# A change to a kernel

A Trainium2 kernel in raw Bass. Each change is traced through the code before it is run; then its result is given, and at the end why.

## The inputs

From the reference program:

~~~python
kernel_name = 'mk_prb_d1_jaxref_r8_417d11'
~~~

The reference program's inputs, by name, type and shape:

~~~text
L0_attn_x: float32 [32, 256, 128]
L0_attn_Wq: float32 [1024, 128]
L0_attn_Wk: float32 [1024, 128]
L0_attn_Wv: float32 [1024, 128]
L0_attn_Wg: float32 [8, 128]
L0_attn_bg: float32 [8]
L0_attn_Wdl: float32 [96, 128]
L0_attn_Lparam: float32 [8, 12]
L0_attn_Wo: float32 [128, 1024]
L0_attn_ln_g: float32 [128]
L0_attn_ln_b: float32 [128]
L0_ffn_rms_w: float32 [128]
L0_ffn_gate_w: float32 [8, 128]
L0_ffn_W1: float32 [8, 128, 512]
L0_ffn_b1: float32 [8, 512]
L0_ffn_W2: float32 [8, 512, 128]
L0_ffn_b2: float32 [8, 128]
~~~

## The kernel

This version passes the check below. Parts that the changes do not touch are left out, as marked.

~~~python
from contextlib import ExitStack
import concourse.bass as bass
import numpy as np
from concourse import mybir
ALU = mybir.AluOpType
ACT = mybir.ActivationFunctionType
F32 = mybir.dt.float32
F32R = mybir.dt.float32r
I32 = mybir.dt.int32
U32 = mybir.dt.uint32
BF16 = mybir.dt.bfloat16
AX_X = mybir.AxisListType.X
P = 128
NB, T, D = 32, 256, 128
H = 8
LV = 9
TW = 4
NP3 = 3
HG = 4
VR = NP3 * TW * LV
CR = NP3 * HG * LV
KR = VR + TW
LW = T - TW + P
NT = NB * T // P
E, F = 8, 512
FT = F // P
# ... lines 27 to 29 left out
VC = H * LV
# ... lines 31 to 36 left out
ST = NT + E
GRP = 4
NG = NT // GRP
CONSTS = 8
NS = 4
def bf16_bits(a):
    return (np.ascontiguousarray(a, np.float32).view(np.uint32) >> 16).astype(np.uint16)
def level_constants():
    d = np.arange(TW)[:, None] - (np.arange(LW)[None, :] - (T - TW))
    lvl = np.where(d <= 0, 0, np.floor(np.log2(np.maximum(d, 1))).astype(int) + 1)
    m = np.zeros((KR, LW), np.float32)
    for p in range(NP3):
# ... lines 49 to 52 left out
    own = np.zeros((VR, T), np.float32)
    for r in range(VR):
        own[r] = np.arange(T) % TW == (r // LV) % TW
    causal = np.zeros((TW, H, T), np.float32)
    for q in range(TW):
        causal[q, :, q::TW] = BIG
    rep = np.zeros((CR, HG, VR), np.float32)
    for p in range(NP3):
        for h in range(HG):
            for q in range(TW):
                for l in range(LV):
                    rep[(p * HG + h) * LV + l, h, (p * TW + q) * LV + l] = 1
    return {
        "c_level": bf16_bits(m), "c_own": own, "c_causal": bf16_bits(causal.reshape(TW, H * T)),
# ... lines 67 to 73 stand in the diff
    ctx = ExitStack()
    with ctx:
        def sb(name, shape, dt=F32):
            return ctx.enter_context(nc.sbuf_tensor(name, shape, dt))
        def psum(name, shape):
            return ctx.enter_context(nc.psum_tensor(name, shape, F32))
        def sem(name):
            return ctx.enter_context(nc.semaphore(name))
        level = sb("level", [KR, LW], BF16)
        own = sb("own", [VR, T])
        rep = sb("rep", [CR, HG, VR], BF16)
        ident = sb("ident", [P, P])
        before = sb("before", [P, P], BF16)
        allones = sb("allones", [P, P], BF16)
# ... lines 88 to 94 stand in the diff
        idle0 = sb("idle0", [1, 1])
        idle = sb("idle", [1, 1])
        wlog = sb("wlog", [P, 2 * VC])
        wlog_p = sb("wlog_p", [P, 2, 2 * VC], F32R)
        zbias = sb("zbias", [VC, 2])
        lng = sb("lng", [P, D])
        lnb = sb("lnb", [P, D])
        wstage = sb("wstage", [P, 4, H * D])
        w1 = wstage[:].rearrange("p a b -> p (a b)").rearrange("p (e f) -> p e f", e=E)
        w2 = sb("w2", [P, E, FT, D])
        m_p = sb("m_p", [P, 2, H, D], F32R)
# ... lines 106 to 112 stand in the diff
        dev = sb("dev", [P, NT])
        lnv = sb("lnv", [P, NT])
        rstd = sb("rstd", [P, NT])
        msq = sb("msq", [P, NT])
# ... lines 117 to 123 stand in the diff
        slotst = sb("slotst", [P, 4], U32)
        got = sb("got", [P, 4, D])
        base = sb("base", [P, 2, 4, D])
        xnb = sb("xnb", [P, 2, D])
        xT_p = sb("xT_p", [P, 2, 2, T], F32R)
# ... lines 129 to 137 left out
        p3 = sb("p3", [VC, NP3, T], BF16)
# ... lines 139 to 148 left out
        y = sb("y", [P, 2, D])
        eflat = expo[:].rearrange("p k h t -> p (k h t)")
        aflat = att[:].rearrange("p k h t -> p (k h t)")
        squares = eflat
        stageT = [aflat[:, 512 * k:512 * k + 512] for k in range(2)]
# ... lines 154 to 167 stand in the diff
        sc = psum("sc", [P, 2, 4, P])
        acc = psum("acc", [P, 4, D])
        arg_bank = [arg[:, k].rearrange("p h t -> p (h t)") for k in range(2)]
        ybank = [acc[:, 2, :], misc[:, 2, 0:D]]
        def staggered(stages, eng):
            low, high = -3, ST + 1
            start, end = NS, (ST - NS) // NS * NS
            def step(k, q, static):
                for off, stage_ in stages:
                    if not static or 0 <= k + off < ST:
                        stage_(k + off, (q + off) % NS)
            for k in range(low, start):
                step(k, k % NS, True)
            with eng.Fori(start // NS, end // NS) as i:
                for q in range(NS):
                    step(NS * i + q, q, False)
            for k in range(end, high):
                step(k, k % NS, True)
        def rounds_of(b):
            if b is None:
                return PREPARE
            if isinstance(b, int) and b == NB - 1:
                return [r for r in BESIDE if r[0] == "U"]
            if isinstance(b, int) and b == NB - 2:
# ... lines 192 to 195 left out
        def count_before(b, full, prepare, short):
            if b is None:
                return 0
            return full * b + (prepare - (short if isinstance(b, int) and b == NB - 1 else 0))
# ... lines 200 to 203 left out
        def bank(b, r):
            shift = 2 if isinstance(b, int) and b == NB - 1 else 0
            return rounds_of(b).index(r) % BANKS if b is None else (len(PREPARE) - shift + rounds_of(b).index(r)) % BANKS
        assert len(BESIDE) % BANKS == 0
        w_in = sem("w_in")
        gate_in = sem("gate_in")
        wlog_in = sem("wlog_in")
        w2_in = sem("w2_in")
        wstage_in = sem("wstage_in")
        base_in0 = sem("base_in0")
        base_in1 = sem("base_in1")
# ... lines 215 to 221 stand in the diff
        ssq_done = sem("ssq_done")
        rstd_step = sem("rstd_step")
        rstd_done = sem("rstd_done")
        xn_done = sem("xn_done")
        rr_step = sem("rr_step")
# ... lines 227 to 243 left out
        w1_ready = sem("w1_ready")
# ... lines 245 to 265 left out
        orstd_done = sem("orstd_done")
        y_done = sem("y_done")
        y_step = sem("y_step")
        scored = sem("scored")
        res_done = sem("res_done")
# ... lines 271 to 283 stand in the diff
        row_out = [sem(f"row_out{q}") for q in range(4)]
        xs_in = [sem(f"xs_in{q}") for q in range(NS)]
        y_out = [sem(f"y_out{q}") for q in range(NS)]
        got_in = [sem(f"got_in{q}") for q in range(4)]
        base_in, base_out = [base_in0, base_in1], [base_out0, base_out1]
        x_dram = a["x"].rearrange("(n p) d -> p n d", p=P)
        out_dram = out.rearrange("(n p) d -> p n d", p=P)
        rows_dram = nc.dram_tensor("rows_by_slot", (ST * P, XW), F32, kind="Internal").ap()
        y_dram = nc.dram_tensor("y_by_slot", (ST * P, D), F32, kind="Internal").ap()
# ... lines 293 to 298 left out
        def _(sp):
            def chunk(c):
                sp.dma_start(xn_all[:, c * XC:(c + 1) * XC, 0:D], x_dram[:, c * XC:(c + 1) * XC, :]).then_inc(x_in[c], 16)
            def flat(t):
                names = " ".join("abcd"[:len(t.shape) - 1])
                return t[:] if len(t.shape) == 2 else t[:].rearrange(f"p {names} -> p ({names})")
            chunk(0)
            chunk(1)
            for dst, name in ((ident, "c_ident"), (gate, "gate"), (rmsw, "rmsw")):
                sp.dma_start(dst[:], a[name]).then_inc(gate_in, 16)
            sp.dma_start(wstage[:], a["w4"].rearrange("k p d -> p k d")).then_inc(wstage_in, 16)
            for dst, name in ((wlog, "wlog"), (zbias, "zbias")):
# ... lines 311 to 319 stand in the diff
            sp.dma_start(flat(w2), a["w2"]).then_inc(w2_in, 16)
            def load_base(b, k, half):
                for n in range(2):
                    if half and n == 1:
                        sp.dma_start(base[:, k, 2:4, :], out_dram[:, bass.ds(2 * b - NB, 2), :]).then_inc(base_in[k], 16)
                    elif half:
                        sp.dma_start(base[:, k, 0:2, :], x_dram[:, bass.ds(2 * b, 2), :]).then_inc(base_in[k], 16)
                    else:
                        sp.dma_start(base[:, k, n:n + 1, :], x_dram[:, bass.ds(2 * b + n, 1), :]).then_inc(base_in[k], 16)
            def store(b, i, k, half):
                if half:
                    sp.wait_ge(res_done, 2 * b - (NB - 2))
                    sp.dma_start(out_dram[:, bass.ds(2 * b, 2), :], base[:, k, 0:2, :]).then_inc(base_out[k], 16)
                    sp.dma_start(out_dram[:, bass.ds(2 * b - NB, 2), :], base[:, k, 2:4, :]).then_inc(base_out[k], 16)
                else:
                    sp.wait_ge(y_step, 3 * b + 3)
                    for n in range(2):
                        sp.dma_start(out_dram[:, bass.ds(2 * b + n, 1), :], base[:, k, n:n + 1, :]).then_inc(base_out[k], 16)
                sp.wait_ge(base_out[k], 32 * i + 32)
            def value_rows(c):
                for p in range(NP3):
                    sp.wait_ge(part_step, 5 * c + (2, 4, 5)[p])
                    for g in range(2):
                        n = HG * LV
                        sp.dma_start(vparts[p * n:(p + 1) * n, g, :], p3[g * n:(g + 1) * n, p, :]).then_inc(vrows, 16)
            load_base(0, 0, False)
            load_base(1, 1, False)
            sp.wait_ge(mn_full, 4)
            sp.dma_start(flat(wstage), a["w1"]).then_inc(w1_in, 16)
            sp.wait_ge(zero_set, 1)
            sp.dma_start(rows_tiles, rowst[:, 0:1, :].broadcast_to([P, ST, XW])).then_inc(zeroed, 16)
# ... lines 351 to 357 left out
            with sp.Fori(1, HALF // 2 - 1) as i:
# ... lines 359 to 362 left out
            for q in range(4):
                sp.wait_ge(row_out[q], 16 * HALF)
            sp.wait_ge(av_done, 3 * HALF)
            for q in range(NS):
                sp.dma_start(xs[:, q, :], rows_tiles[:, q, :]).then_inc(xs_in[q], 16)
            for q in range(NS):
                sp.wait_ge(xf_done, q + 1)
                sp.dma_start(xs[:, q, :], rows_tiles[:, NS + q, :]).then_inc(xs_in[q], 16)
            def exchange(k, q, last):
                sp.wait_ge(yx_done, k + 1)
                sp.dma_start(y_tiles[:, bass.ds(k, 1), :], yb[:, q:q + 1, :]).then_inc(y_out[q], 16)
                if not last:
                    sp.wait_ge(xf_done, k + (NS + 1))
                    sp.dma_start(xs[:, q:q + 1, :], rows_tiles[:, bass.ds(k + 2 * NS, 1), :]).then_inc(xs_in[q], 16)
            with sp.Fori(0, ST // NS - 2) as i:
                for q in range(NS):
                    exchange(NS * i + q, q, False)
            for k in range(ST - 2 * NS, ST):
                exchange(k, k % NS, True)
            body(HALF, HALF // 2, 0, False, True)
            body(HALF + 1, HALF // 2, 1, True, True)
            with sp.Fori(HALF // 2 + 1, NB // 2 - 1) as i:
# ... lines 385 to 390 left out
        def _(pe):
            def three_passes(dst, lhs, rhs):
                nc.tensor.matmul(dst, lhs(0), rhs(0), start=True, stop=False)
                nc.tensor.matmul(dst, lhs(0), rhs(1), start=False, stop=False)
                return nc.tensor.matmul(dst, lhs(1), rhs(0), start=False, stop=True)
            def mn_products():
                pe.wait_ge(wstage_in, 16)
                for k in range(4):
                    src = 2 * (k // 2)
                    for q in range(4):
                        h = 4 * (k % 2) + q
                        dst = (sc[:, k % 2] if k < 2 else misc[:, k - 1, :].rearrange("p (h d) -> p h d", d=D))[:, q]
                        mm = nc.tensor.matmul(dst, wstage[:, src, h * D:(h + 1) * D], wstage[:, src + 1, h * D:(h + 1) * D],
                                              start=True, stop=True)
                    mm.then_inc(mn_full, 1)
            def router(c):
                groups = range(c * NG // 4, (c + 1) * NG // 4)
                pe.wait_ge(xn_done, c + 1)
                for j in groups:
                    for n in range(GRP):
                        mm = nc.tensor.transpose(arg_bank[j % 2][:, n * P:(n + 1) * P], xn_all[:, j * GRP + n, 0:D], ident[:])
                    mm.then_inc(turned, 1)
# ... lines 413 to 415 left out
            def logit_group(j):
                pe.wait_ge(unturned, j + 1)
                for n in range(GRP):
                    at = (j * GRP + n) * E
                    mm = nc.tensor.matmul(acc[:].rearrange("p a d -> p (a d)")[:, at:at + E], stageT[j % 2][:, n * P:(n + 1) * P], gate[:],
                                          start=True, stop=True, skip_group_check=True)
                mm.then_inc(logit_full, 1)
            def ranks():
                pe.wait_ge(onehot_done, 1)
                nc.tensor.matmul(arg_bank[0], before[:], onehot, start=True, stop=True)
                nc.tensor.matmul(arg_bank[1], allones[:], onehot, start=True, stop=True).then_inc(rank_full, 1)
# ... lines 427 to 429 left out
            def r_turn(b, r, c):
                pe.wait_ge(xnb_done, c + 1)
                free_bank(b, r)
                for n in range(2):
                    mm = nc.tensor.transpose(misc[:, bank(b, r), n * P:(n + 1) * P], xnb[:, n], ident[:])
                mm.then_inc(misc_full, 1)
            def r_logits(b, r, k, turn):
                pe.wait_ge(misc_used, nth(b, turn) + 1)
                free_bank(b, r)
                for g in range(2):
                    mm = three_passes(misc[0:VC, bank(b, r), g * T:(g + 1) * T], lambda p: wlog_p[:, p, g * VC:(g + 1) * VC],
                                      lambda p: xT_p[:, k, p, :])
                mm.then_inc(misc_full, 1)
            def r_z(b, k, part):
                for n in part:
                    r = f"Z{n}"
                    free_bank(b, r)
                    for q in range(2):
                        mm = three_passes(misc[:, bank(b, r), q * T:(q + 1) * T], lambda p: m_p[:, p, 2 * n + q, :],
                                          lambda p: xT_p[:, k, p, :])
                    mm.then_inc(misc_full, 1)
            def r_u(b, k, part):
                for n in part:
# ... lines 453 to 455 left out
                    three_passes(misc[:, bank(b, r), :], lambda p: xT_p[:, k, p, ks * P:(ks + 1) * P],
                                 lambda p: n_p[:, p, half * 512:(half + 1) * 512]).then_inc(misc_full, 1)
            def r_gt(b, c):
                pe.wait_ge(scan_done, c + 1)
                free_bank(b, "GT")
                for n in range(2):
                    mm = nc.tensor.transpose(misc[:, bank(b, "GT"), n * VC:(n + 1) * VC], gsum[:, n * P:(n + 1) * P], ident[0:VC, 0:VC])
                mm.then_inc(misc_full, 1)
            def r_v(b, c, n):
                r = f"V{n}"
                pe.wait_ge(vrows, NP3 * 2 * 16 * c + NP3 * 2 * 16)
                free_bank(b, r)
                for q in range(2):
                    h = 2 * n + q
                    mm = nc.tensor.matmul(misc[0:VR, bank(b, r), q * T:(q + 1) * T], rep[:, h % HG, :], vparts[:, h // HG, :],
                                          start=True, stop=True)
                mm.then_inc(misc_full, 1)
            def arguments(b, k, n, first):
# ... lines 474 to 478 left out
                for j in range(P // TW):
                    t = qt * P + j * TW
                    w = T - TW - (t - ks * P)
                    mm = nc.tensor.matmul(arg[:, j // 16, :, (j % 16) * TW:(j % 16 + 1) * TW], level[:, w:w + P],
                                          val[:, :, t:t + TW], start=(j % 16 == 0), stop=True, skip_group_check=True)
                mm.then_inc(arg_full, 1)
            def scores(b, k, n, first, halves=(0, 1)):
                ks, qt = UNITS[n]
                for half in halves:
# ... lines 488 to 491 left out
                    three_passes(sc[:, half], lambda p: xT_p[:, k, p, ks * P:(ks + 1) * P],
                                 lambda p: z_p[:, p, 4 * half:4 * half + 4, qt * P:(qt + 1) * P]).then_inc(s_full, 1)
            def weigh(b, n, first, heads=range(H)):
# ... lines 495 to 500 left out
                for h in heads:
                    mm = nc.tensor.matmul(acc[:, qt, :], att[:, n, h, :], u[:, ks, h * D:(h + 1) * D],
                                          start=(h == 0 and n < 2), stop=(h == H - 1 and n != 1))
                if H - 1 in heads:
                    mm.then_inc(av_done, 1)
            def body(b, k, first=False, left=NB, seam=False):
# ... lines 507 to 535 left out
                weigh(b, 1, first, first_heads)
                if one:
                    for n in range(3):
                        r_v(b, c, n)
                weigh(b, 1, first, last_heads)
# ... lines 541 to 579 stand in the diff
            pe.wait_ge(gate_ready, 1)
            router(0)
            router(1)
            pe.wait_ge(mn_used, 4)
            r_turn(None, "T0", 0)
# ... lines 585 to 590 left out
            pe.wait_ge(w_in, W_IN)
# ... lines 592 to 612 left out
        def _(act):
            nc.scalar.preload_act_table_set("natural_log_exp_and_others")
            act.wait_ge(const_set, CONSTS)
            def high(b, r, dst, src):
                act.wait_ge(misc_full, nth(b, r) + 1)
                nc.scalar.copy(dst, src).then_inc(high_done, 1)
# ... lines 619 to 623 left out
            def spread(c):
                act.wait_ge(ssq_done, c + 1)
                t = slice(c * XC, (c + 1) * XC)
                nc.scalar.activation(lnv[:, t], dev[:, t], ACT.Ln, bias=consts[:, 0:1], scale=1.0 / D).then_inc(rstd_step, 1)
                act.wait_ge(rstd_step, c + 1)
                nc.scalar.activation(rstd[:, t], lnv[:, t], ACT.Exp, scale=-0.5).then_inc(rstd_done, 1)
            def turned_out(c, part=range(NG // 4)):
                for j in (c * NG // 4 + n for n in part):
# ... lines 632 to 634 left out
                    nc.scalar.copy(stageT[j % 2], arg_bank[j % 2]).then_inc(unturned, 1)
            def turn(b, r, k):
                high(b, r, xT_p[:, k, 0, :], misc[:, bank(b, r), 0:T])
            def logits(b, r):
                act.wait_ge(misc_full, nth(b, r) + 1)
                for g in range(2):
                    nc.scalar.activation(zz[:, g, :], misc[0:VC, bank(b, r), g * T:(g + 1) * T], ACT.Identity,
                                         bias=zbias[:, g:g + 1]).then_inc(zz_done, 1)
            def softlog(b, r, c):
# ... lines 644 to 646 left out
                nc.scalar.activation(na[:], na[:], ACT.Ln, bias=consts[0:VC, 1:2]).then_inc(l1_done, 1)
            def loglam(c):
                act.wait_ge(sp_done, c + 1)
                nc.scalar.activation(lnlam[:], zz[:, 0, :], ACT.Ln, bias=consts[0:VC, 2:3]).then_inc(lnlam_done, 1)
            def z_out(b, part):
                for n in part:
                    high(b, f"Z{n}", z_p[:, 0, 2 * n:2 * n + 2, :], misc[:, bank(b, f"Z{n}"), :].rearrange("p (h t) -> p h t", h=2))
            def exps(b, k, n, first):
# ... lines 655 to 659 left out
                for h in range(H):
                    ins = nc.scalar.activation(expo[:, m, h, :].rearrange("p (a c) -> p a c", a=2), arg[:, :, h, :], ACT.Exp,
                                               bias=negG[:, k, ks, h:h + 1])
                ins.then_inc(exp_done, 1)
            def out_rstd(b):
                act.wait_ge(ostat_done, b + 1)
                nc.scalar.activation(orstd[:], odev[:], ACT.Ln, bias=consts[:, 0:1], scale=1.0 / D).then_inc(olog_done, 1)
                act.wait_ge(olog_done, b + 1)
                nc.scalar.activation(orstd[:], orstd[:], ACT.Exp, scale=-0.5).then_inc(orstd_done, 1)
            def body(b, k, first=False, left=NB):
# ... lines 670 to 681 left out
                    turn(b, "T", k)
                if one:
                    z_out(b, (0, 1))
                if two:
                    logits(b, "DL")
# ... lines 687 to 704 stand in the diff
            square(1)
            spread(1)
            for k in range(2):
                act.wait_ge(mn_full, 3 + k)
                nc.scalar.copy(n_p[:, 0, 512 * k:512 * k + 512], misc[:, 1 + k, :]).then_inc(n_high, 1)
# ... lines 710 to 726 left out
            nc.scalar.activation(lnv[:], msq[:], ACT.Ln, bias=consts[:, 3:4], scale=1.0 / D).then_inc(rr_step, 1)
# ... lines 728 to 748 left out
        def _(dve):
            nc.vector.memset(rowst[:, 0, :], 0.0).then_inc(zero_set, 1)
            fills = [(consts[:, 0:1], 1e-5), (consts[:, 1:2], 1.0), (consts[:, 2:3], LAM_MIN), (consts[:, 3:4], 1e-6), (ones[:], 1.0),
                     (ones128[:], 1.0), (idle0[:], 0.0), (xn_all[:, :, D:XW], 0.0)]
            assert len(fills) == CONSTS
            for dst, v in fills:
                nc.vector.memset(dst, v).then_inc(const_set, 1)
            def col(t, c):
                return t[:, c * XC:(c + 1) * XC].rearrange("p (t a) -> p t a", a=1).broadcast_to([P, XC, D])
            def centre(c):
# ... lines 759 to 761 left out
                nc.vector.tensor_reduce(ssum[:, t], xc, AX_X, ALU.add).then_inc(chunk_step, 1)
                dve.wait_ge(chunk_step, 3 * c + 1)
                nc.vector.tensor_scalar(mean[:, t], ssum[:, t], 1.0 / D, None, ALU.mult).then_inc(chunk_step, 1)
                dve.wait_ge(chunk_step, 3 * c + 2)
                nc.vector.tensor_tensor(xc, xc, col(mean, c), ALU.subtract).then_inc(chunk_step, 1)
            def deviation(c):
                dve.wait_ge(sq_done, c + 1)
                nc.vector.tensor_reduce(dev[:, c * XC:(c + 1) * XC], squares.rearrange("p (t d) -> p t d", d=D), AX_X,
                                        ALU.add).then_inc(ssq_done, 1)
            def scale(c):
                xc = xn_all[:, c * XC:(c + 1) * XC, 0:D]
                dve.wait_ge(rstd_done, c + 1)
                nc.vector.tensor_tensor(xc, xc, col(rstd, c), ALU.mult).then_inc(xn_done, 1)
            def split_weights():
# ... lines 776 to 779 left out
                for k in range(2):
                    dve.wait_ge(mn_full, 1 + k)
                    hi, lo = m_p[:, 0, 4 * k:4 * k + 4, :], m_p[:, 1, 4 * k:4 * k + 4, :]
                    nc.vector.tensor_scalar(hi, sc[:, k], float(D) ** -0.5, None, ALU.mult).then_inc(mn_step, 1)
                    dve.wait_ge(mn_step, k + 1)
                    nc.vector.scalar_tensor_tensor(out=lo, in0=sc[:, k], scalar=float(D) ** -0.5, in1=as_f32(hi), op0=ALU.mult,
                                                   op1=ALU.subtract).then_inc(mn_used, 1)
                for k in range(2):
                    dve.wait_ge(n_high, k + 1)
                    at = slice(512 * k, 512 * k + 512)
                    nc.vector.tensor_tensor(n_p[:, 1, at], misc[:, 1 + k, :], as_f32(n_p[:, 0, at]), ALU.subtract).then_inc(mn_used, 1)
            def low(b, r, dst, src, hi):
                dve.wait_ge(high_done, nth_cut(b, r) + 1)
                nc.vector.tensor_tensor(dst, src, as_f32(hi), ALU.subtract).then_inc(misc_used, 1)
            def turn(b, r, k):
                low(b, r, xT_p[:, k, 1, :], misc[:, bank(b, r), 0:T], xT_p[:, k, 0, :])
            def z_out(b, part):
                for n in part:
                    low(b, f"Z{n}", z_p[:, 1, 2 * n:2 * n + 2, :], misc[:, bank(b, f"Z{n}"), :].rearrange("p (h t) -> p h t", h=2),
                        z_p[:, 0, 2 * n:2 * n + 2, :])
            def u_out(b, part):
                for n in part:
                    dve.wait_ge(misc_full, nth(b, f"U{n}") + 1)
                    nc.vector.tensor_copy(u[:, n // 2, (n % 2) * 512:(n % 2 + 1) * 512], misc[:, bank(b, f"U{n}"), :]).then_inc(misc_used, 1)
            def minus_abs(c):
                dve.wait_ge(zz_done, 2 * c + 2)
                nc.vector.scalar_tensor_tensor(out=na[:], in0=zz[:], scalar=-1.0, in1=zz[:], op0=ALU.mult, op1=ALU.min).then_inc(misc_used, 1)
            def softplus_scan(c):
                dve.wait_ge(l1_done, c + 1)
                nc.vector.scalar_tensor_tensor(out=zz[:], in0=zz[:], scalar=0.0, in1=na[:], op0=ALU.max, op1=ALU.add).then_inc(sp_done, 1)
                dve.wait_ge(sp_done, c + 1)
                nc.vector.tensor_tensor_scan(gsum[:], ones[:], zz[:, 1, :], 0.0, ALU.mult, ALU.subtract).then_inc(scan_done, 1)
            def parts(c, first=False):
                dve.wait_ge(lnlam_done, c + 1)
                dve.wait_ge(scan_done, c + 1)
                nc.vector.tensor_tensor(v32[:], lnlam[:], gsum[:], ALU.add).then_inc(part_step, 1)
                if not first:
                    dve.wait_ge(vrows, NP3 * 2 * 16 * c)
# ... lines 818 to 825 left out
            def gates_out(b, k):
                dve.wait_ge(misc_full, nth(b, "GT") + 1)
                src = misc[:, bank(b, "GT"), 0:2 * VC].rearrange("p (a h l) -> p a h l", a=2, l=LV)[:, :, :, 0]
                nc.vector.tensor_scalar(negG[:, k], src, -1.0, None, ALU.mult).then_inc(misc_used, 1)
            def values_out(b, part=range(4)):
                for n in part:
                    r = f"V{n}"
                    dve.wait_ge(misc_full, nth(b, r) + 1)
                    nc.vector.tensor_tensor(val[0:VR, 2 * n:2 * n + 2, :], misc[0:VR, bank(b, r), :].rearrange("p (h t) -> p h t", h=2),
                                            own[:].rearrange("p (a t) -> p a t", a=1).broadcast_to([VR, 2, T]), ALU.mult).then_inc(misc_used, 1)
            def products(b, k, n, first, halves=(0, 1)):
# ... lines 837 to 841 left out
                for half in halves:
                    dve.wait_ge(s_full, 6 * b + (2 * n + half + 1))
                    nc.vector.tensor_tensor(att[:, n, 4 * half:4 * half + 4, :], sc[:, half], expo[:, m, 4 * half:4 * half + 4, :],
                                            ALU.mult).then_inc(mult_done, 1)
            def moments(st, total, diff, mu, dv, done, c):
                nc.vector.tensor_tensor(diff[:], st[:, :, 1], st[:, :, 4], ALU.subtract).then_inc(done, 1)
                nc.vector.tensor_tensor(total[:], st[:, :, 1:3], st[:, :, 4:6], ALU.add).then_inc(done, 1)
                dve.wait_ge(done, c + 2)
                nc.vector.tensor_tensor(diff[:], diff[:], diff[:], ALU.mult).then_inc(done, 1)
                nc.vector.tensor_scalar(mu[:], total[:, :, 0], 0.5, None, ALU.mult).then_inc(done, 1)
                dve.wait_ge(done, c + 4)
                return nc.vector.scalar_tensor_tensor(out=dv[:], in0=diff[:], scalar=D / 4.0, in1=total[:, :, 1], op0=ALU.mult, op1=ALU.add)
            def statistics(b):
                dve.wait_ge(av_done, 3 * b + 3)
                nc.vector.tensor_tensor(o[:], acc[:, 0:2, :], xn_all[:, bass.ds(2 * b, 2), 0:D], ALU.add).then_inc(ln_step, 1)
# ... lines 857 to 861 left out
            def normalise(b):
                if not (isinstance(b, int) and b == 0):
                    dve.wait_ge(y_step, 3 * b)
                dve.wait_ge(orstd_done, b + 1)
                nc.vector.tensor_scalar(y[:, 0, :], o[:, 0, :], omean[:, 0:1], orstd[:, 0:1], ALU.subtract, ALU.mult).then_inc(ln_step, 1)
                nc.vector.tensor_scalar(y[:, 1, :], o[:, 1, :], omean[:, 1:2], orstd[:, 1:2], ALU.subtract, ALU.mult).then_inc(y_done, 1)
# ... lines 868 to 897 left out
            def sort():
                count = [0]
                def then(ins):
                    count[0] += 1
                    ins.then_inc(sort_step, 1)
                    dve.wait_ge(sort_step, count[0])
                def te(x):
                    return x.rearrange("p (t e) -> p t e", e=E)
                def over_e(col):
                    return col.rearrange("p (t a) -> p t a", a=1).broadcast_to([P, NT, E])
                def over_t(row, n=NT):
                    return row.rearrange("p (a e) -> p a e", a=1).broadcast_to([P, n, E])
# ... lines 910 to 914 left out
                rms = xn_all[:, :, C_RMS:C_RMS + 1].broadcast_to([P, NT, E])
                then(nc.vector.tensor_tensor(te(logit), te(acc[:].rearrange("p a d -> p (a d)")), rms, ALU.mult))
                then(nc.vector.tensor_reduce(top, te(logit), AX_X, ALU.max))
                then(nc.vector.tensor_tensor(te(gap), te(logit), over_e(top), ALU.subtract))
                then(nc.vector.tensor_scalar(low, gap, 0.0, float(E), ALU.is_lt, ALU.mult))
                then(nc.vector.tensor_tensor(te(low), te(low), over_t(eid[:]), ALU.add))
                then(nc.vector.tensor_reduce(expert, te(low), AX_X, ALU.min))
                then(nc.vector.tensor_tensor(te(oh), over_t(eid[:]), over_e(expert), ALU.is_equal))
                nc.vector.tensor_copy(onehot, oh).then_inc(onehot_done, 1)
                dve.wait_ge(score_exp, 1)
                then(nc.vector.tensor_reduce(top, te(gap), AX_X, ALU.add))
                then(nc.vector.reciprocal(xn_all[:, :, C_SCORE], top))
                yield
                dve.wait_ge(rank_full, 1)
                then(nc.vector.tensor_copy(pos, arg_bank[1]))
                for e in range(E):
                    ins = nc.vector.tensor_tensor_scan(te(carry)[:, :, e], ones128[:, 0:NT], te(pos)[:, :, e], 0.0, ALU.mult, ALU.add)
                    if e < E - 1:
                        ins.then_inc(sort_step, 1)
                        count[0] += 1
                then(ins)
                nc.vector.tensor_copy(total, te(carry)[:, NT - 1, :]).then_inc(sort_step, 1)
                count[0] += 1
                then(nc.vector.tensor_tensor(pos, carry, pos, ALU.subtract))
                kp = kP[:].rearrange("p (a t) -> p a t", a=1).broadcast_to([P, E, NT])
                many = total.rearrange("p (e a) -> p e a", a=1).broadcast_to([P, E, NT])
                g7 = grid[7].rearrange("p (e t) -> p e t", e=E)
                then(nc.vector.tensor_tensor(g7, many, kp, ALU.is_gt))
                then(nc.vector.tensor_reduce(tiles, g7, AX_X, ALU.add))
                then(nc.vector.tensor_tensor_scan(ends, ones128[:, 0:E], tiles, 0.0, ALU.mult, ALU.add))
                then(nc.vector.tensor_tensor(starts, ends, tiles, ALU.subtract))
                then(nc.vector.tensor_scalar(starts, starts, float(P), None, ALU.mult))
                then(nc.vector.tensor_tensor(te(pos), te(pos), over_t(starts), ALU.add))
                then(nc.vector.tensor_tensor(pos, pos, arg_bank[0], ALU.add))
                then(nc.vector.tensor_tensor(pos, pos, oh, ALU.mult))
                then(nc.vector.tensor_reduce(expert, te(pos), AX_X, ALU.add))
                then(nc.vector.tensor_copy(slot[:], expert))
                tg = tgrid.rearrange("p (t e) -> p t e", e=E)
                tid = tileid[:].rearrange("p (t a) -> p t a", a=1).broadcast_to([P, ST, E])
# ... lines 954 to 960 stand in the diff
                    dve.wait_ge(xs_in[q], 16 * ((k - q) // NS) + 16 if isinstance(k, int) else 4 * (k - q) + 16)
# ... lines 962 to 982 stand in the diff
            scale(0)
            deviation(1)
            scale(1)
            centre(2)
# ... lines 987 to 999 left out
            nc.vector.tensor_tensor(msq[:], dev[:], rstd[:], ALU.mult).then_inc(rr_step, 1)
            dve.wait_ge(rr_step, 1)
            nc.vector.tensor_tensor(msq[:], msq[:], rstd[:], ALU.mult).then_inc(rr_step, 1)
            dve.wait_ge(w_in, W_IN)
# ... lines 1004 to 1023 left out
        def _(pool):
            def pair(t):
                return t[:].rearrange("p (a d) -> p a d", a=1).broadcast_to([P, 2, D])
            def stage_x(b):
                nc.gpsimd.tensor_copy(xnb[:], xn_all[:, bass.ds(2 * b, 2), 0:D]).then_inc(xnb_done, 1)
            def carry_wait():
                nc.gpsimd.tensor_tensor(idle[:], idle0[:], idle0[:], ALU.add)
            def send_rows(b, first):
# ... lines 1032 to 1034 left out
                nc.gpsimd.tensor_copy(slotst[:], slot[:, bass.ds(4 * b, 4)]).then_inc(row_copy, 1)
                nc.gpsimd.tensor_copy(rowst[:], xn_all[:, bass.ds(4 * b, 4), :]).then_inc(row_copy, 1)
                pool.wait_ge(row_copy, 2 * b + 2)
                carry_wait()
                for q in range(4):
                    nc.gpsimd.indirect_dma_start(out=rows_dram, out_offset=bass.IndirectOffsetOnAxis(ap=slotst[:, q:q + 1], axis=0),
                                                 in_=rowst[:, q, :], in_offset=None).then_inc(row_out[q], 16)
            def fetch_rows(b):
                if not (isinstance(b, int) and b == HALF):
                    pool.wait_ge(res_done, 2 * b - NB)
                nc.gpsimd.tensor_copy(slotst[:, 0:2], slot[:, bass.ds(2 * b, 2)]).then_inc(slot_copy, 1)
                nc.gpsimd.tensor_copy(slotst[:, 2:4], slot[:, bass.ds(2 * b - NB, 2)]).then_inc(slot_copy, 1)
                pool.wait_ge(slot_copy, 2 * b - (NB - 2))
                carry_wait()
                for q in range(4):
                    nc.gpsimd.indirect_dma_start(out=got[:, q, :], out_offset=None, in_=y_dram,
                                                 in_offset=bass.IndirectOffsetOnAxis(ap=slotst[:, q:q + 1], axis=0)).then_inc(got_in[q], 16)
            def finish(b, i, k, half):
                pool.wait_ge(y_done, b + 1)
                pool.wait_ge(ln_step, 4 * b + 4)
                nc.gpsimd.tensor_tensor(y[:], y[:], pair(lng), ALU.mult).then_inc(y_step, 1)
                pool.wait_ge(y_step, 3 * b + 1)
                nc.gpsimd.tensor_tensor(y[:], y[:], pair(lnb), ALU.add).then_inc(y_step, 1)
                pool.wait_ge(base_in[k], 32 * i + 32)
                pool.wait_ge(y_step, 3 * b + 2)
                nc.gpsimd.tensor_tensor(base[:, k, 0:2, :], base[:, k, 0:2, :], y[:], ALU.add).then_inc(y_step, 1)
                if half:
                    for q in range(4):
                        pool.wait_ge(got_in[q], 16 * b - 16 * (HALF - 1))
                    for n, t in ((0, 2 * b), (1, 2 * b - NB)):
                        score = xn_all[:, bass.ds(t, 2), C_SCORE:C_SCORE + 1].broadcast_to([P, 2, D])
                        nc.gpsimd.tensor_tensor(got[:, 2 * n:2 * n + 2, :], got[:, 2 * n:2 * n + 2, :], score, ALU.mult).then_inc(scored, 1)
                    pool.wait_ge(y_step, 3 * b + 3)
                    for n in range(2):
                        pool.wait_ge(scored, 2 * b - (NB - n - 1))
                        part = base[:, k, 2 * n:2 * n + 2, :]
                        nc.gpsimd.tensor_tensor(part, part, got[:, 2 * n:2 * n + 2, :], ALU.add).then_inc(res_done, 1)
            def body(b, i, k, half, first=False, more=True):
                if more:
                    pool.wait_ge(misc_full, nth(None if first else b - 1, "T1" if first else "T") + 1)
                    stage_x(b + 2)
                if half:
                    fetch_rows(b - 1)
                elif not (isinstance(b, int) and b == HALF):
# ... lines 1079 to 1102 stand in the diff
            nc.gpsimd.tensor_scalar(wstage[:].rearrange("p a b -> p (a b)"), wstage[:].rearrange("p a b -> p (a b)"), rmsw[:, 0:1], None,
                                    ALU.mult).then_inc(w1_ready, 1)
            pool.wait_ge(sorted_, 1)
            pool.wait_ge(zeroed, 16)
            body(0, 0, 0, False, first=True)
# ... lines 1108 to 1111 left out
            for q in range(NS):
                pool.wait_ge(y_out[q], 16 * (ST // NS))
            body(HALF, HALF // 2, 0, False)
            body(HALF + 1, HALF // 2, 1, True)
            with pool.Fori(HALF // 2 + 1, NB // 2 - 1) as i:
                body(2 * i, i, 0, True)
                body(2 * i + 1, i, 1, True)
            body(NB - 2, NB // 2 - 1, 0, True, more=False)
            body(NB - 1, NB // 2 - 1, 1, True, more=False)
# ... lines 1121 to 1127 stand in the diff
    from concourse import mybir as _mybir
    from concourse.bass_utils import run_bass_kernel_spmd as _run
    g = {n: _np.asarray(v) for n, v in inputs.items()}
    wdl = g["L0_attn_Wdl"].reshape(H, 12, D)[:, :LV].reshape(VC, D)
    wgr = _np.repeat(g["L0_attn_Wg"], LV, axis=0)
    lp = g["L0_attn_Lparam"][:, :LV].reshape(VC)
    bg = _np.repeat(g["L0_attn_bg"], LV)
    by_head = lambda w: w.reshape(H, D, D).transpose(1, 0, 2).reshape(D, H * D)
    data = {
        "x": g["L0_attn_x"].reshape(NB * T, D),
        "wlog": _np.concatenate([wdl, wgr]).T, "zbias": _np.stack([lp, bg], 1),
        "lng": _np.tile(g["L0_attn_ln_g"][None], (P, 1)), "lnb": _np.tile(g["L0_attn_ln_b"][None], (P, 1)),
# ... lines 1140 to 1146 stand in the diff
    }
    nc = _bacc.Bacc("TRN2", target_bir_lowering=False, num_devices=1)
    arrays, args = {}, {}
    for name in NAMES:
        v = _np.ascontiguousarray(data[name])
        arrays[f"in_{name}"] = v
        args[name] = nc.dram_tensor(f"in_{name}", v.shape, _mybir.dt.from_np(v.dtype), kind="ExternalInput").ap()
    out = nc.dram_tensor("out_0", (NB * T, D), _mybir.dt.from_np(_np.dtype("float32")), kind="ExternalOutput").ap()
    build(nc, args, out)
    r = _run(nc, [arrays], core_ids=[0])
    return r.results[0]["out_0"].reshape(NB, T, D)
~~~

## The check

Each version is built for the chip and then run in the instruction-level simulator with its race detector on. The run must end, and the outputs must be finite and agree with the reference within bounds. A version can fail by a data race, a semaphore race, a deadlock, NaN or inf, wrong values, a read of memory that it has not written, or a refusal by the build. The simulator fills memory that was never written with NaN and refuses most reads of bytes that still belong to an earlier tile. The race detector takes semaphore waits and drains, with what follows from them, as order. Queue order serves between TensorE's matmuls and transposes, except in the row-tile case below; on another engine it does not order a compute instruction's write after an earlier compute instruction's read, whatever the distance. It also counts as data races, when nothing orders them, two engines on one PSUM bank and 32-partition quadrant, reads included; two matmuls from different row tiles of one tiling mode into one bank and quadrant; and two Pool instructions in which different Q7 cores both read or both write the same 16 partitions, the cores being counted from each operand's start partition. A wait on an engine's compute instruction covers its earlier compute instructions. Most reads of SBUF or PSUM bytes last written under another tensor's name are refused, padding included.

## Change 1, to the kernel above

~~~diff
--- before.py
+++ after.py
@@ -67,7 +67,6 @@
         "c_before": bf16_bits(np.triu(np.ones((P, P), np.float32), 1)), "c_all": bf16_bits(np.ones((P, P), np.float32)),
         "c_eid": np.tile(np.arange(E, dtype=np.float32), (P, 1)), "c_kP": np.tile(P * np.arange(NT, dtype=np.float32), (P, 1)),
         "c_tile": np.tile(np.arange(ST, dtype=np.float32), (P, 1)),
-        "c_prow": np.stack([np.arange(NP3 * E) % E, -1.0 * (np.arange(NP3 * E) >= E), -1.0 * (np.arange(NP3 * E) >= 2 * E)], 1).astype(np.float32),
         "c_rep": bf16_bits(rep.reshape(CR, HG * VR)), "c_ident": np.eye(P, dtype=np.float32),
     }
 def build(nc, a, out):
@@ -88,7 +87,6 @@
         eid = sb("eid", [P, E])
         kP = sb("kP", [P, NT])
         tileid = sb("tileid", [P, ST])
-        prow = sb("prow", [NP3 * E, 3])
         ones128 = sb("ones128", [P, P])
         ones = sb("ones", [VC, T])
         consts = sb("consts", [P, 4])
@@ -106,7 +104,8 @@
         n_p = sb("n_p", [P, 2, H * D], F32R)
         gate = sb("gate", [P, E])
         rmsw = sb("rmsw", [P, 1])
-        bparts = sb("bparts", [NP3 * E, F + D], BF16)
+        b1t = sb("b1t", [P, E, FT])
+        b2row = sb("b2row", [P, E, D])
         xn_all = sb("xn_all", [P, NT, XW])
         ssum = sb("ssum", [P, NT])
         mean = sb("mean", [P, NT])
@@ -117,7 +116,6 @@
         slot = sb("slot", [P, NT], U32)
         texp = sb("texp", [P, ST])
         texpi = sb("texpi", [1, ST], I32)
-        tsel = sb("tsel", [NP3 * E, ST])
         small = sb("small", [P, 8, E])
         small64 = sb("small64", [P, 2, NT])
         rowst = sb("rowst", [P, 4, XW])
@@ -154,14 +152,11 @@
         grid = [(eflat, aflat)[k // 4][:, 512 * (k % 4):512 * (k % 4) + 512] for k in range(8)]
         onehot = grid[6][:, 0:NT * E // 2].bitcast(BF16)
         tgrid = eflat[:, 0:ST * E]
-        bias32 = sb("bias32", [NP3 * E, F + D])
-        biasr = sb("biasr", [NP3 * E, F + D])[:]
         xs = eflat[:, 0:NS * XW].rearrange("p (k d) -> p k d", k=NS)
         xf = eflat[:, 528:528 + 2 * D].rearrange("p (k d) -> p k d", k=2)
-        hb = eflat[:, 1024:1024 + 2 * F].rearrange("p (k f) -> p k f", k=2)
+        w1cur = eflat[:, 1024:1024 + 2 * F].rearrange("p (k f) -> p k f", k=2)
         hT = aflat[:, 0:2 * F].rearrange("p (k f) -> p k f", k=2)
         xfT = aflat[:, 1024:1024 + 2 * D].rearrange("p (k d) -> p k d", k=2)
-        sel = aflat[0:NP3 * E, 1280:1280 + NS * D // 2].bitcast(BF16).rearrange("p (k d) -> p k d", k=NS)
         yb = got
         misc = psum("misc", [P, BANKS, 512])
         arg = psum("arg", [P, 2, H, 64])
@@ -215,7 +210,6 @@
         base_out0 = sem("base_out0")
         base_out1 = sem("base_out1")
         const_set = sem("const_set")
-        bias_step = sem("bias_step")
         gate_ready = sem("gate_ready")
         chunk_step = sem("chunk_step")
         sq_done = sem("sq_done")
@@ -271,13 +265,11 @@
         row_copy = sem("row_copy")
         slot_copy = sem("slot_copy")
         xf_done = sem("xf_done")
-        sel_done = sem("sel_done")
+        w1_done = sem("w1_done")
         xT_full = sem("xT_full")
         xT_done = sem("xT_done")
         h_full = sem("h_full")
         h_done = sem("h_done")
-        hT_full = sem("hT_full")
-        hT_done = sem("hT_done")
         yx_full = sem("yx_full")
         yx_done = sem("yx_done")
         x_in = [sem(f"x_in{c}") for c in range(4)]
@@ -311,9 +303,9 @@
                 sp.dma_start(dst[:], a[name]).then_inc(wlog_in, 16)
             chunk(2)
             chunk(3)
-            for dst, name in ((prow, "c_prow"), (bias32, "bias"), (eid, "c_eid"), (kP, "c_kP"), (tileid, "c_tile"), (own, "c_own"),
+            for dst, name in ((b1t, "b1t"), (b2row, "b2row"), (eid, "c_eid"), (kP, "c_kP"), (tileid, "c_tile"), (own, "c_own"),
                               (lng, "lng"), (lnb, "lnb")):
-                sp.dma_start(dst[:], a[name]).then_inc(w_in, 16)
+                sp.dma_start(flat(dst), a[name]).then_inc(w_in, 16)
             for dst, name in ((before, "c_before"), (allones, "c_all"), (level, "c_level"), (rep, "c_rep")):
                 sp.dma_start(flat(dst), a[name].bitcast(BF16)).then_inc(w_in, 16)
             sp.dma_start(val[VR:KR].rearrange("p h t -> p (h t)"), a["c_causal"].bitcast(BF16)).then_inc(w_in, 16)
@@ -541,39 +533,34 @@
                 if one:
                     r_v(b, c, 3)
             def experts():
-                def expert_of(n, k):
+                def expert_of(k):
                     return nc.tensor.value_load(texpi[0:1, bass.ds(k, 1)], min_val=0, max_val=E - 1)
                 def turn_rows(k, q):
                     pe.wait_ge(xf_done, k + 1)
                     nc.tensor.transpose(sc[:, q % 2, 0, :], xf[:, q % 2, :], ident[:]).then_inc(xT_full, 1)
                 def hidden(k, q):
-                    e = expert_of(0, k)
                     pe.wait_ge(xT_done, k + 1)
-                    pe.wait_ge(sel_done, k + 1)
-                    nc.tensor.matmul(arg_bank[q % 2], sel[:, q, :], bparts[:, 0:F], start=True, stop=False)
-                    nc.tensor.matmul(arg_bank[q % 2], xfT[:, q % 2, :], w1[:, bass.ds(e, 1), :].rearrange("p a f -> p (a f)"),
-                                     start=False, stop=True).then_inc(h_full, 1)
-                def turn_hidden(k, q):
-                    pe.wait_ge(h_done, k + 1)
+                    pe.wait_ge(w1_done, k + 1)
+                    if not (isinstance(k, int) and k < 2):
+                        pe.wait_ge(h_done, FT * k - FT)
                     for t in range(FT):
-                        mm = nc.tensor.transpose(misc[:, q % 2, t * P:(t + 1) * P], hb[:, q % 2, t * P:(t + 1) * P], ident[:])
-                    mm.then_inc(hT_full, 1)
+                        nc.tensor.matmul(arg_bank[q % 2][:, t * P:(t + 1) * P], w1cur[:, q % 2, t * P:(t + 1) * P], xfT[:, q % 2, :],
+                                         start=True, stop=True, skip_group_check=True).then_inc(h_full, 1)
                 def project(k, q):
-                    e = expert_of(1, k)
-                    pe.wait_ge(hT_done, k + 1)
+                    e = expert_of(k)
                     if not (isinstance(k, int) and k < 2):
                         pe.wait_ge(yx_done, k - 1)
-                    nc.tensor.matmul(ybank[q % 2], sel[:, q, :], bparts[:, F:F + D], start=True, stop=False)
                     for t in range(FT):
+                        pe.wait_ge(h_done, FT * k + (t + 1))
                         mm = nc.tensor.matmul(ybank[q % 2], hT[:, q % 2, t * P:(t + 1) * P],
-                                              w2[:, bass.ds(e, 1), t, :].rearrange("p a d -> p (a d)"), start=False, stop=(t == FT - 1))
+                                              w2[:, bass.ds(e, 1), t, :].rearrange("p a d -> p (a d)"), start=(t == 0), stop=(t == FT - 1))
                     mm.then_inc(yx_full, 1)
                 weigh(HALF - 1, 2, False)
                 pe.wait_ge(w2_in, 16)
                 pe.wait_ge(w1_ready, 1)
                 pe.wait_ge(misc_used, nth(HALF - 1, "V3") + 1)
                 pe.wait_ge(mult_done, 6 * HALF)
-                staggered(((2, turn_rows), (1, hidden), (0, turn_hidden), (-1, project)), pe)
+                staggered(((2, turn_rows), (1, hidden), (0, project)), pe)
                 pe.wait_ge(yx_done, ST)
             mn_products()
             pe.wait_ge(gate_in, 48)
@@ -687,18 +674,16 @@
                 if one:
                     z_out(b, (2, 3))
             def experts():
-                def rows_turned(k, q):
-                    act.wait_ge(xT_full, k + 1)
+                def silu(k, q):
+                    e = nc.scalar.value_load(texpi[0:1, bass.ds(k, 1)], min_val=0, max_val=E - 1)
                     if not (isinstance(k, int) and k < 2):
-                        act.wait_ge(h_full, k - 1)
-                    nc.scalar.copy(xfT[:, q % 2, :], sc[:, q % 2, 0, :]).then_inc(xT_done, 1)
-                def silu(k, q):
-                    act.wait_ge(h_full, k + 1)
-                    if not (isinstance(k, int) and k < 2):
-                        act.wait_ge(hT_full, k - 1)
-                    nc.scalar.activation(hb[:, q % 2, :], arg_bank[q % 2], ACT.Silu).then_inc(h_done, 1)
+                        act.wait_ge(yx_full, k - 1)
+                    for t in range(FT):
+                        act.wait_ge(h_full, FT * k + (t + 1))
+                        nc.scalar.activation(hT[:, q % 2, t * P:(t + 1) * P], arg_bank[q % 2][:, t * P:(t + 1) * P], ACT.Silu,
+                                             bias=b1t[:, bass.ds(e, 1), t]).then_inc(h_done, 1)
                 nc.scalar.preload_act_table_set("silu_and_others")
-                staggered(((2, rows_turned), (1, silu)), act)
+                staggered(((1, silu),), act)
                 nc.scalar.preload_act_table_set("natural_log_exp_and_others")
             square(0)
             spread(0)
@@ -954,7 +939,6 @@
                 then(nc.vector.tensor_tensor(tg, over_t(ends, ST), tid, ALU.is_le))
                 then(nc.vector.tensor_reduce(texp[:], tg, AX_X, ALU.add))
                 then(nc.vector.tensor_scalar(texp[:], texp[:], float(E - 1), None, ALU.min))
-                then(nc.vector.tensor_scalar(tsel[:], texp[0:NP3 * E, :], prow[:, 0:1], None, ALU.is_equal))
                 nc.vector.tensor_copy(texpi[:], texp[0:1, :]).then_inc(sorted_, 1)
             def experts():
                 def scale_rows(k, q):
@@ -962,21 +946,23 @@
                     if not (isinstance(k, int) and k < 2):
                         dve.wait_ge(xT_full, k - 1)
                     nc.vector.tensor_scalar(xf[:, q % 2, :], xs[:, q, 0:D], xs[:, q, C_RMS:C_RMS + 1], None, ALU.mult).then_inc(xf_done, 1)
-                def select(k, q):
-                    if not (isinstance(k, int) and k < NS):
-                        dve.wait_ge(yx_full, k - 3)
-                    nc.vector.tensor_scalar(sel[:, q, :], ones128[0:NP3 * E, :], tsel[:, bass.ds(k, 1)], None, ALU.mult).then_inc(sel_done, 1)
-                def hidden_turned(k, q):
-                    dve.wait_ge(hT_full, k + 1)
+                def fetch_w1(k, q):
+                    e = nc.vector.value_load(texpi[0:1, bass.ds(k, 1)], min_val=0, max_val=E - 1)
                     if not (isinstance(k, int) and k < 2):
-                        dve.wait_ge(yx_full, k - 1)
-                    nc.vector.tensor_copy(hT[:, q % 2, :], misc[:, q % 2, :]).then_inc(hT_done, 1)
+                        dve.wait_ge(h_full, FT * k - FT)
+                    nc.vector.tensor_copy(w1cur[:, q % 2, :], w1[:, bass.ds(e, 1), :].rearrange("p a f -> p (a f)")).then_inc(w1_done, 1)
+                def rows_turned(k, q):
+                    dve.wait_ge(xT_full, k + 1)
+                    nc.vector.tensor_copy(xfT[:, q % 2, :], sc[:, q % 2, 0, :]).then_inc(xT_done, 1)
                 def output(k, q):
+                    e = nc.vector.value_load(texpi[0:1, bass.ds(k, 1)], min_val=0, max_val=E - 1)
                     dve.wait_ge(yx_full, k + 1)
                     if not (isinstance(k, int) and k < NS):
                         dve.wait_ge(y_out[q], 16 * ((k - q) // NS) if isinstance(k, int) else 4 * (k - q))
-                    nc.vector.tensor_copy(yb[:, q, :], ybank[q % 2]).then_inc(yx_done, 1)
-                staggered(((3, scale_rows), (2, select), (0, hidden_turned), (-1, output)), dve)
+                    nc.vector.tensor_tensor(yb[:, q, :], ybank[q % 2], b2row[:, bass.ds(e, 1), :].rearrange("p a d -> p (a d)"),
+                                            ALU.add).then_inc(yx_done, 1)
+                dve.wait_ge(w1_ready, 1)
+                staggered(((-1, output), (3, scale_rows), (2, fetch_w1), (2, rows_turned)), dve)
             centre(0)
             centre(1)
             deviation(0)
@@ -1079,24 +1065,12 @@
                     send_rows(b, first)
                 if not first:
                     finish(b - 1, i - (1 - k), 1 - k, half)
-            bw = lambda c: prow[:, c:c + 1].broadcast_to([NP3 * E, F + D])
             pool.wait_ge(const_set, CONSTS)
             pool.wait_ge(gate_in, 48)
             nc.gpsimd.tensor_scalar(gate[:], gate[:], rmsw[:, 0:1], None, ALU.mult).then_inc(gate_ready, 1)
             pool.wait_ge(xn_done, 1)
             stage_x(0)
             pool.wait_ge(w_in, W_IN)
-            steps = [(bparts[:], bias32[:], None), (biasr, bparts[:], 1), (bias32[:], bias32[:], biasr), (bparts[:], bias32[:], None),
-                     (biasr, bparts[:], 2), (bparts[:], bias32[:], biasr)]
-            for n, (dst, src, by) in enumerate(steps):
-                if by is None:
-                    ins = nc.gpsimd.tensor_copy(dst, src)
-                elif isinstance(by, int):
-                    ins = nc.gpsimd.tensor_tensor(dst, src, bw(by), ALU.mult)
-                else:
-                    ins = nc.gpsimd.tensor_tensor(dst, src, by, ALU.add)
-                ins.then_inc(bias_step, 1)
-                pool.wait_ge(bias_step, n + 1)
             pool.wait_ge(misc_full, nth(None, "T0") + 1)
             stage_x(1)
             pool.wait_ge(w1_in, 16)
@@ -1121,7 +1095,7 @@
             fetch_rows(NB - 1)
             finish(NB - 1, NB // 2 - 1, 1, True)
 NAMES = ["x", "wlog", "zbias", "lng", "lnb", "w4", "c_level", "c_own", "c_causal", "c_rep", "c_ident",
-         "gate", "rmsw", "bias", "w1", "w2", "c_before", "c_all", "c_eid", "c_kP", "c_tile", "c_prow"]
+         "gate", "rmsw", "b1t", "b2row", "w1", "w2", "c_before", "c_all", "c_eid", "c_kP", "c_tile"]
 def kernel(**inputs):
     import numpy as _np
     import concourse.bacc as _bacc
@@ -1140,7 +1114,8 @@
         "w4": _np.stack([by_head(g["L0_attn_Wq"]), by_head(g["L0_attn_Wk"]), by_head(g["L0_attn_Wv"]),
                          by_head(g["L0_attn_Wo"].T)]),
         "gate": g["L0_ffn_gate_w"].T, "rmsw": g["L0_ffn_rms_w"][:, None],
-        "bias": _np.tile(_np.concatenate([g["L0_ffn_b1"], g["L0_ffn_b2"]], 1), (NP3, 1)),
+        "b1t": g["L0_ffn_b1"].reshape(E, FT, P).transpose(2, 0, 1).reshape(P, E * FT),
+        "b2row": _np.tile(g["L0_ffn_b2"].reshape(1, E * D), (P, 1)),
         "w1": g["L0_ffn_W1"].transpose(1, 0, 2).reshape(D, E * F),
         "w2": g["L0_ffn_W2"].reshape(E, FT, P, D).transpose(2, 0, 1, 3).reshape(P, E * FT * D),
         **level_constants(),
~~~

### Trace

1. Hunks in order.
 - `c_prow` and `prow` go.
 - `bparts` is replaced by `b1t` [P,8,4] and `b2row` [P,8,128].
 - `tsel`, `bias32`, `biasr` and `sel` go. `hb` becomes `w1cur` on the same bytes, eflat 1024:2048.
 - Semaphores `bias_step`, `sel_done`, `hT_full` and `hT_done` go; `w1_done` comes.
 - SP loads `b1t` and `b2row` through `flat` on `w_in`.
 - PE: `hidden` makes four matmuls into one `arg_bank`, already transposed; `turn_hidden` goes; `project` moves from offset -1 to 0.
 - ACT: `silu` runs in four quarters with a bias and writes `hT`; `rows_turned` leaves it.
 - DVE: `fetch_w1` and `rows_turned` come, `output` adds `b2row`, and `select` and `hidden_turned` go.
 - Pool: the split of the biases goes.
 - Host: data and `NAMES` follow.

2. Do the loads still meet `W_IN`? The first tuple had 8 entries (prow, bias32, eid, kP, tileid, own, lng, lnb) and has 8 now. `flat` leaves 2-D tensors alone and turns `b1t` into [P,32] and `b2row` into [P,1024]. The host arrays are P by E*FT = 32 and P by E*D = 1024. The counts and shapes agree.
 Space: 128 + 4096 bytes are added. `bparts` 1280, `bias32` 2560, `biasr` 2560, `tsel` 288 and `prow` 12 are removed, so the total shrinks.

3. Is the arithmetic right? `matmul(arg_bank[..][:, t*P..], w1cur[.., t*P..], xfT)` gives `w1.T @ xT`, that is [hidden unit in chunk t, token]. The bias `b1t[:, bass.ds(e, 1), t]` is [P,1], and `reshape(E, FT, P).transpose(2, 0, 1)` puts b1[e, t*128+p] there. `project` uses `hT` as [f, token] with `w2[:, e, t, :]`, starts at t == 0 and yields [token, D]. `output` adds b2 across partitions from the tiled row. The values agree with silu(xW1+b1)W2+b2.

4. Loop bounds. ST = 64+8 = 72, start = 4, end = 68. The static head is k = -3..3, the Fori covers 4..67, and the tail is 68..72.
 For DVE, offset 3 at k = 67 gives 70, and offset -1 at k = 72 gives 71. `project` at offset 0 ends at 71, so `pe.wait_ge(yx_done, ST)` can be met. For the first dynamic trip, `output(3)` waits `y_out[3] >= 4*(3-3) = 0`, which is harmless.

5. Is there a cycle? Take PE step 10.
 - `turn_rows(12)` needs xf_done 13, given by `scale_rows(12)` in DVE step 9.
 - `hidden(11)` needs xT_done 12 and w1_done 12, both DVE step 9. It also needs h_done 40, which is `silu(9)`.
 - `project(10)` needs yx_done 9, from `output(8)` in DVE step 9. It also needs h_done 41..44, from `silu(10)`, fed by `hidden(10)` in PE step 9.
 DVE step 9 itself needs yx_full 9 (`project(8)`), xT_full 11, h_full 40 (`hidden(9)`, PE step 8) and xT_full 12 (first in PE step 9). ACT `silu(10)` needs yx_full 9, so `project(8)`. Every edge points backwards.
 SP: `scale_rows(12)` needs the load made in `exchange(4)`, which waits yx_done 5 and xf_done 9. That is met, so no deadlock appears.

6. Reuse of SBUF buffers.
 - `xfT`: `rows_turned(k)` waits only `xT_full, k + 1`. Could `hidden(k-2)` still be reading? The DVE has just passed `dve.wait_ge(h_full, FT * k - FT)` in `fetch_w1(k)`, which counts all four matmuls of `hidden(k-2)`. Closed. The same line guards `w1cur`.
 - `hT`: `silu(k)` waits yx_full k-1, so `project(k-2)` is finished.
 - `xf`: xT_full k-1 covers `turn_rows(k-2)`.
 - `sc`: `turn_rows(k+2)` follows `hidden(k)`, which waited xT_done k+1.
 - `w1cur` over old `expo`: `scale_rows` waited `xs_in` first, and SP issued those loads after `av_done >= 3*HALF`, which follows the products. Ordered.

7. Index reads. `texpi` is written by the DVE before `sorted_`. The DVE sequencer later waits on its own `ln_step` chain in `statistics`, and a wait on a compute instruction covers the engine's earlier compute instructions. PE waits `mult_done, 6 * HALF`, later than the sort. The ACT body waits are partly left out, so its order to `texpi` is not shown there. `w1` is guarded by `dve.wait_ge(w1_ready, 1)`.

8. Operands. `output` has one PSUM tensor and one SBUF tensor, which is legal, and writes `yb` in SBUF. ACT reads PSUM with a [P,1] bias, which is legal. Four `start=True` matmuls in disjoint columns clear only has_written bits, and nothing accumulates across them, so the data stands.

9. PSUM banks in the quarters. `arg` is [P,2,8,64], so `arg_bank[k]` is 512 fp32, exactly one 2 KiB bank. PE now issues, for t = 0..3, a matmul into columns t*128.. of this one bank, each with `.then_inc(h_full, 1)`. ACT waits `act.wait_ge(h_full, FT * k + (t + 1))` and then reads `arg_bank[q % 2][:, t * P:(t + 1) * P]`.
 For k = 0: matmul 0 raises h_full to 1, and ACT may start reading columns 0:128 of bank 0 on all quadrants. PE meanwhile issues matmul 1 into columns 128:256 of the same bank, on the same partitions. Is there a wait between them? `hidden` waits only xT_done, w1_done and, from k = 2, `h_done, FT * k - FT`, all before its t loop. Nothing orders matmuls 1..3 after the activation of t = 0, and that activation does not wait for h_full 4.
 The Trainium skill (PSUM, bank collisions) puts the hazard at bank and quadrant, with disjoint columns still colliding.

10. Does another wait order this pair by chance? For k = 5 the activation of t = 0 waits yx_full 4 and h_full 21, while matmul 22 follows matmul 21 with no wait. The pair is open at k = 0, mid-loop and at k = 71. The old code raised `h_full` only after the last matmul into the bank, so the pair is new.

11. Other banks. `ybank` alternates acc and misc bank 2; `project(k)` waits yx_done k-1, so the read of `output(k-2)` is finished, and yx_full is raised only on the last matmul. `sc` parities use separate banks. Those are clean.

12. Weighing: values, progress and buffer reuse all hold on the printed lines. The quarter-wise handover of `arg_bank` lets PE write and ACT read one bank and quadrant with no order, in every expert tile. The forecast is a data race by PSUM bank conflict, first met at `hidden(0)` against `silu(0)`.

Verdict before the run: it fails with a data race (chance of passing: 5 in 100).

### Result

The version failed with a data race.

~~~text
PsumBankConflict: PSUM bank conflict (core 0): Activation READ(arg) and the earlier PE WRITE(arg) both use PSUM bank 3, partitions 0-31, and nothing orders them: the earlier instruction is PE instruction #3274 and engine Activation is only synchronized with PE instructions through #3271.
Prior Instruction I-1894 :  PE Matmult out=[dt.float32@arg_set+384:[[1024, 128], [1, 128]]] in=[dt.float32@att_set+1024:[[3072, 128], [1, 128]], dt.float32@expo_set+1408:[[2048, 128], [1, 128]]] start_tensor_calc=True stop_tensor_calc=True tile_size=(128, 128) tile_position=(0, 0)  update:S[h_full]++1
Current Instruction I-4459 : ACT Activation out=[dt.float32@att_set:[[3072, 128], [1, 128]]] in=[dt.float32@arg_set:[[1024, 128], [1, 128]], dt.float32@b1t_set:R[Activation_tmp_4457][[32, 128], [4, 1]], 1, 0] func=ActivationFunctionType.Silu  update:S[h_done]++1
~~~

## Trying a fix

Step 9 found this fault. The current instruction reads `arg_set` at 0, `silu`'s t = 0; the prior writes `arg_set+384`, `hidden`'s t = 3. PE #3274 against the covered #3271 is three matmuls short. ACT must count all four before its first read.

~~~diff
--- before.py
+++ after.py
@@ -679,6 +679,6 @@
                     if not (isinstance(k, int) and k < 2):
                         act.wait_ge(yx_full, k - 1)
+                    act.wait_ge(h_full, FT * k + FT)
                     for t in range(FT):
-                        act.wait_ge(h_full, FT * k + (t + 1))
                         nc.scalar.activation(hT[:, q % 2, t * P:(t + 1) * P], arg_bank[q % 2][:, t * P:(t + 1) * P], ACT.Silu,
                                              bias=b1t[:, bass.ds(e, 1), t]).then_inc(h_done, 1)
~~~

Each `silu(k)` now starts after the last matmul of `hidden(k)`, and `hidden(k+2)` already waits for `h_done` 4k + 4, so both directions are ordered. `hidden(k)` needs nothing from `silu(k)`, so no cycle arises, and the per-quarter `h_done` counts stay. No space is added. The remaining risk is a later fault that the early stop hid, for instance at the return to the attention body; the printed waits make that unlikely. Chance of passing: 88 in 100.

The patched version passed the check.

The pass confirms that one wait for `FT * k + FT` before the quarter loop orders every write into the bank before the first read; no later fault showed in the check. The patched version was not run on a chip. The patch cures the fault and gives up only the overlap of early quarters with the later matmuls of the same tile. The `h_full` count in `fetch_w1` needed no change.

## Why change 1 failed

The deciding rule is the Trainium skill's PSUM page: two engines conflict by bank and quadrant, disjoint columns included. Before the change, `h_full` was raised once, on the last matmul into `arg_bank`, and one activation read the bank after it.

A chip can be harmed: nothing keeps the two accesses apart, and by that page accesses that overlap in time raise `PSUM_COLLISION` and colliding reads mostly return wrong data.

The trace in hindsight. The forecast was right. Step 9 decided it, by setting the per-matmul increments beside the bank's 2 KiB size. Step 10 ruled out any chance ordering.

Step 7 left Activation's order to `texpi` resting on left-out lines. The patched version keeps the same `value_load` and passed the check.

To carry over. When a change splits one handover of a PSUM tile into several column slices, check whether the slices share a 2 KiB bank and a 32-partition quadrant. If they do, each read must be ordered against every matmul into that bank and quadrant, not only the one that wrote its own columns: either the reader waits for the last of them, or the later matmuls wait for the read.
